# A change to a kernel

A Trainium2 kernel in raw Bass. Each change is traced through the code before it is run; then its result is given, and at the end why.

## The inputs

From the reference program:

~~~python
kernel_name = 'mk_sandwich_d4_jaxref_r8_18dee2'
~~~

The reference program's inputs, by name, type and shape:

~~~text
L0_attn_x: float32 [8, 256, 128]
L0_attn_qkv_w: float32 [128, 384]
L0_attn_qkv_b: float32 [384]
L0_attn_out_w: float32 [128, 128]
L0_attn_out_b: float32 [128]
L0_ffn_sg: float32 [352, 128]
L0_ffn_su: float32 [352, 128]
L0_ffn_sd: float32 [128, 352]
L0_ffn_rg: float32 [7, 352, 128]
L0_ffn_ru: float32 [7, 352, 128]
L0_ffn_rd: float32 [7, 128, 352]
L0_ffn_wr: float32 [7, 128]
L0_ffn_rb: float32 [7]
L1_attn_w_qkv: float32 [128, 384]
L1_attn_w_out: float32 [128, 128]
L1_attn_b_out: float32 [128]
L1_ffn_Wp1: float32 [128, 128]
L1_ffn_bp1: float32 [128]
L1_ffn_Wp2: float32 [128, 8]
L1_ffn_bp2: float32 [8]
L1_ffn_W1: float32 [8, 128, 256]
L1_ffn_b1: float32 [8, 256]
L1_ffn_W2: float32 [8, 256, 128]
L1_ffn_b2: float32 [8, 128]
L1_ffn_Wo: float32 [128, 128]
L1_ffn_bo: float32 [128]
L2_attn_Wq: float32 [128, 1024]
L2_attn_Wk: float32 [128, 256]
L2_attn_Wv: float32 [128, 256]
L2_attn_Wpost: float32 [1024, 128]
L2_ffn_Wp1: float32 [128, 128]
L2_ffn_bp1: float32 [128]
L2_ffn_Wp2: float32 [128, 8]
L2_ffn_bp2: float32 [8]
L2_ffn_W1: float32 [8, 128, 256]
L2_ffn_b1: float32 [8, 256]
L2_ffn_W2: float32 [8, 256, 128]
L2_ffn_b2: float32 [8, 128]
L2_ffn_Wo: float32 [128, 128]
L2_ffn_bo: float32 [128]
L3_attn_Wq: float32 [128, 128]
L3_attn_Wk: float32 [128, 128]
L3_attn_Wv: float32 [128, 128]
L3_attn_Wo: float32 [128, 128]
L3_ffn_centroid: float32 [8, 128]
L3_ffn_Wg: float32 [8, 128, 342]
L3_ffn_bg: float32 [8, 342]
L3_ffn_W1: float32 [8, 128, 342]
L3_ffn_b1: float32 [8, 342]
L3_ffn_W2: float32 [8, 342, 128]
L3_ffn_b2: float32 [8, 128]
~~~

## The kernel

This version passes the check below. Parts that the changes do not touch are left out, as marked.

~~~python
from contextlib import ExitStack
import numpy as np
import concourse.bass as bass
from concourse import mybir
F32 = mybir.dt.float32
F32R = mybir.dt.float32r
U32 = mybir.dt.uint32
I32 = mybir.dt.int32
BF16 = mybir.dt.bfloat16
ALU = mybir.AluOpType
ACT = mybir.ActivationFunctionType
AX = mybir.AxisListType.X
P = 128
SEQS = 8
SEQ = 256
T = SEQ // P
TILES = SEQS * T
NH = 16
NG = 4
# ... lines 20 to 24 left out
D64 = 64
# ... lines 26 to 30 left out
RUN = RT * P
RUNS = TILES // RT
DEPTH = 2
class Signal:
    def __init__(self, sem, per):
        self.sem, self.per = sem, per
    def credit(self, eng):
        eng.sem_inc(self.sem, DEPTH * self.per)
    def at(self, i, c, back=0):
# ... lines 40 to 45 left out
        self.sem, self.sig, self.per, self.n = sem, Signal(sem, per), per, 0
# ... lines 47 to 58 left out
        for part in list(parts):
# ... lines 60 to 95 left out
class Stage:
# ... lines 97 to 101 left out
        self.ps = ctx.enter_context(nc.psum_tensor(f"{name}_banks", [P, 8, BANK], F32))
    def sb(self, name, shape, dt=F32):
        return self.ctx.enter_context(self.nc.sbuf_tensor(f"{self.name}_{name}", shape, dt))
    def sem(self, name):
        self.sems.append(self.nc.alloc_semaphore(name=f"{self.name}_{name}"))
        return self.sems[-1]
# ... lines 108 to 112 left out
class Norm:
# ... lines 114 to 135 left out
    def power(self, nc, pool, i, minus_half):
        pool.wait_ge(self.var_ready.sem, self.var_ready.at(i, 1))
# ... lines 138 to 142 left out
def add_normed(nc, dve, chain, norm, i, x, tile0, f):
    dve.wait_ge(norm.rstd_ready.sem, norm.rstd_ready.at(i, 1))
    for j in range(norm.n):
        last = norm.apply(nc, j, f[:, j, :], f[:, j, :])
# ... lines 147 to 149 left out
        last = nc.vector.tensor_tensor(x[:, tile0 + j, :], x[:, tile0 + j, :], f[:, j, :], ALU.add)
# ... lines 151 to 153 left out
        self.sem, self.n = sem, 0
# ... lines 155 to 159 left out
def attention8(nc, g, layer, key, prefetch=None, background=None):
    causal, rope = layer == 0, layer == 1
    HS = 3 if causal else 4
    S = 2 * HS
# ... lines 164 to 169 left out
    with ExitStack() as ctx:
        st = Stage(nc, ctx, f"a{layer}")
        ps = st.ps
        at = columns(g.w[key], ATT8[layer])
# ... lines 174 to 179 left out
        yT = st.sb("yT", [P, SEQ])
        qk = st.sb("qk", [P, 2 * SEQ])
        rot = st.sb("rot", [P, 2 * SEQ])
        hi = st.sb("hi", [P, 2 * SEQ], F32R)
        lo = st.sb("lo", [P, 2 * SEQ], F32R)
# ... lines 185 to 198 left out
        loaded = g.loaded[key]
# ... lines 200 to 212 left out
        valid = range(SEQS)
# ... lines 214 to 226 left out
        def _(sp):
            if prefetch:
                prefetch(sp)
            def place(i, h):
                sp.wait_ge(mrow_ready, 2 * i + h + 1)
# ... lines 232 to 241 left out
        def _(pool):
# ... lines 243 to 251 left out
            def step(s, u):
                i0, ip, i4 = s, s - 1, s - 5
# ... lines 254 to 259 left out
                if u == (1 if causal else DI) and i0 in valid:
                    pool.wait_ge(in_var, i0 + 1)
# ... lines 262 to 269 left out
                if u == (3 if causal else 4) and ip in valid:
                    if ip >= 1:
                        pool.wait_ge(stack_ps, 4 * ip)
                    for k in range(2):
                        pool.wait_ge(hi_ready, 2 * ip + k + 1)
                        nc.gpsimd.tensor_tensor(lo[:, half(k)], qk[:, half(k)], hi[:, half(k)].bitcast(F32),
                                                ALU.subtract).then_inc(lo_ready, 1)
# ... lines 277 to 285 left out
        def _(dve):
# ... lines 287 to 289 left out
            def operands():
                dve.wait_ge(g.loaded["shared"], 48)
                nc.vector.tensor_copy(spread[:, :, :], g.spread[:, :, :]).then_inc(spread_ready, 1)
                dve.wait_ge(loaded, 16)
                if causal:
                    dve.wait_ge(g.loaded["first"], 32)
# ... lines 296 to 324 left out
            def step(s, u):
                i0, ip, i1, i3, i4 = s, s - 1, s - 2, s - 4, s - 5
# ... lines 327 to 330 left out
                if u == DI and i0 in valid:
                    if causal and i0 % 2 == 0:
                        dve.wait_ge(g.x_loaded[i0 // 2], 16)
                    moments("in", i0, lambda j: x[:, i0 * T + j, :], in_var)
                if u == MQ and ip in valid:
# ... lines 336 to 338 left out
                    if rope:
                        nc.vector.tensor_tensor(qk[:, :], ps[:, 1, :], at["cos"], ALU.mult).then_inc(cos_ready, 1)
# ... lines 341 to 346 left out
                if u == MV and ip in valid and causal:
                    dve.wait_ge(v_ps, ip + 1)
# ... lines 349 to 356 left out
                if u == MQ + 1 and ip in valid and rope:
# ... lines 358 to 360 left out
                    nc.vector.tensor_tensor(rot[:, :], ps[:, 1, :], at["sin"], ALU.mult).then_inc(rot_ready, 1)
                if u == DY and i0 in valid:
                    dve.wait_ge(in_rstd, i0 + 1)
                    if i0 >= 2:
                        dve.wait_ge(yT_ps, i0 - 1)
# ... lines 366 to 404 left out
        def _(act):
            nc.scalar.preload_act_table(ACT.Exp)
            def to_sbuf(i, h, jj):
# ... lines 408 to 411 left out
                nc.scalar.activation(raw[:, 2 * pair(i, h) + jj, :], ps[:, 6, 0:SEQ], ACT.Copy).then_inc(raw_ready, 1)
# ... lines 413 to 418 left out
            def stacked(i, n):
# ... lines 420 to 423 left out
                bank = ps[:, 1 - n % 2, :].rearrange("p (g t) -> p g t", g=2)
                g2 = 2 * (n % 2)
                if n < 2:
                    nc.scalar.activation(QT[i % 3][:, g2:g2 + 2, :], bank, ACT.Copy).then_inc(stack_ready, 1)
# ... lines 428 to 430 left out
            def high(i, k):
# ... lines 432 to 435 left out
                nc.scalar.activation(hi[:, half(k)], qk[:, half(k)], ACT.Copy).then_inc(hi_ready, 1)
            def row(i, h):
# ... lines 438 to 440 left out
                nc.scalar.activation(mrow[h][:, :], ps[0:2 * NG, h, 0:SEQ], ACT.Copy,
                                     scale=-1.0).then_inc(mrow_ready, 1)
            def step(s, u):
# ... lines 444 to 450 left out
                if u == 0 and ip in valid:
                    act.wait_ge(yT_ps, ip + 1)
                    if ip >= 1:
                        act.wait_ge(v_ps, ip)
                        act.wait_ge(rot_ps if rope else qk_ps, ip)
                    nc.scalar.activation(yT[:, :], ps[:, 0, 0:SEQ], ACT.Copy).then_inc(yT_ready, 1)
                if u == 0 and i2 in valid:
                    row(i2, 1)
                if u == MV and ip in valid and rope:
                    act.wait_ge(v_ps, ip + 1)
# ... lines 461 to 464 left out
                    nc.scalar.activation(V[ip % 4][:, :, :, 0:D8],
                                         ps[:, 0, 0:SEQ].rearrange("p (t h d) -> p t h d", t=T, h=NH),
                                         ACT.Copy).then_inc(v_ready, 1)
# ... lines 468 to 476 left out
                if u == MO and i3 in valid:
# ... lines 478 to 480 left out
                    nc.scalar.activation(cxT[:, :], ps[:, 7, 0:SEQ], ACT.Copy).then_inc(cxT_ready, 1)
# ... lines 482 to 485 left out
        def _(pe):
            mm = nc.tensor.matmul
            pe.wait_ge(loaded, 16)
            pe.wait_ge(g.loaded["first"], 32)
# ... lines 490 to 565 left out
            def pick(i, h):
                pe.wait_ge(raw_ready, 4 * i + 2 * h + 2)
                if h == 0 and i == 0:
                    pe.wait_ge(g.loaded["shared"], 48)
# ... lines 570 to 583 left out
            def step(s, u):
# ... lines 585 to 600 left out
                if u == 1 and ip in valid:
                    pe.wait_ge(yT_ready, ip + 1)
                    if i2 in valid:
                        pe.wait_ge(mrow_ready, 2 * i2 + 2)
# ... lines 605 to 610 left out
                    last.then_inc(v_ps, 1)
# ... lines 612 to 624 left out
                if ip in valid:
                    for n in stacks(u):
# ... lines 627 to 633 left out
                        if n == 1:
                            pe.wait_ge(v_ready, ip + 1)
                            if i1 in valid:
                                pe.wait_ge(mrow_ready, 2 * i1 + 1)
# ... lines 638 to 662 left out
            for s in range(SLOTS):
                for u in range(S):
# ... lines 665 to 672 left out
                    elif n and s == SEQS + 1:
                        pe.wait_ge(mrow_ready, 2 * (s - 3) + 2)
# ... lines 675 to 677 left out
def load_experts(eng, layer, src_gu, src_down, w):
    n = ROUTED[layer]
    last_rows = F_EXP[layer] - (FC - 1) * P
    if n < NE:
        eng.dma_start(w["raw_gu"][:, :], src_gu[n, :, :]).then_inc(w["loaded"], 16)
        for c in range(FC):
            r = P if c < FC - 1 else last_rows
            eng.dma_start(w["raw_down"][0:r, c, :], src_down[n, c * P:c * P + r, :]).then_inc(w["loaded"], 16)
    eng.dma_start(w["gu_lo"][:, :, :].bitcast(F32), src_gu[0:n, :, :].rearrange("e p f -> p e f")).then_inc(w["loaded"], 16)
    for c in range(FC):
        r = P if c < FC - 1 else last_rows
        eng.dma_start(w["down"][0:r, :, c, 1, :].bitcast(F32),
                      src_down[0:n, c * P:c * P + r, :].rearrange("e p d -> p e d")).then_inc(w["loaded"], 16)
def expert_weights(nc, ctx, layer):
    n, width = ROUTED[layer], 2 * F_EXP[layer]
    def sb(name, shape, dt=F32R):
        return ctx.enter_context(nc.sbuf_tensor(f"e{layer}_{name}", shape, dt))
# ... lines 695 to 699 left out
    w["loaded"] = ctx.enter_context(nc.semaphore(f"e{layer}_loaded"))
    w["parts"] = 16 + 16 * FC
    return w
MOE = {
# ... lines 704 to 753 left out
def experts(nc, g, layer, key, w, mix=None, bias=None, out=None):
# ... lines 755 to 764 left out
    with ExitStack() as ctx:
        st = Stage(nc, ctx, f"m{layer}")
        ps = st.ps
        at = columns(g.w[key], MOE[layer])
        yrow = [st.sb(f"yrow{k}", [P, TILES, ROW]) for k in range(2)]
        yT = [st.sb(f"yT{k}", [P, RUN]) for k in range(2)]
# ... lines 771 to 821 left out
            bias_hi, bias_lo = (st.sb(f"bias_{k}", [BIAS_ROWS, BIAS // BIAS_ROWS], F32R) for k in ("hi", "lo"))
# ... lines 823 to 832 left out
        loaded = g.loaded[key]
# ... lines 834 to 870 left out
        bank = 4 if by_distance else 7
        logits, ranked = ps[:, bank, 448:480], ps[:, bank, 256:320]
        counted, c2_sum = ps[:, bank, 384:384 + NE], ps[:, bank, 400:400 + NE]
# ... lines 874 to 887 left out
        def tiles(r):
            return slice(r * RT, r * RT + RT)
        @block.sync
        def _(sp):
            if by_distance:
                sp.dma_start(bias_raw[:, :], bias).then_inc(bias_loaded, 16)
                sp.wait_ge(g.bias_zeroed, 16)
                for k, part in enumerate((bias_hi, bias_lo)):
                    sp.wait_ge((bias_high, bias_low)[k], 1)
                    sp.dma_start(g.bias[k:k + 1, :].bitcast(F32), part[:, :].bitcast(F32)).then_inc(bias_placed, 16)
# ... lines 898 to 979 left out
        def _(dve):
            dve.wait_ge(loaded, 16)
            nc.vector.tensor_scalar(region[:, :], at["iota"], float(TOKENS), None, ALU.mult).then_inc(region_ready, 1)
            if by_distance:
                nc.vector.memset(ones_f[:, :], 1.0)
                nc.vector.tensor_tensor(c2[:, 0:NE], at["router"], at["router"], ALU.mult).then_inc(c2_ready, 1)
                nc.vector.tensor_scalar(c2[:, 2 * NE:3 * NE], at["router"], -2.0, None, ALU.mult).then_inc(c2_ready, 1)
# ... lines 987 to 996 left out
            def tables():
# ... lines 998 to 1004 left out
                if by_distance:
                    dve.wait_ge(bias_high, 1)
                    nc.vector.tensor_tensor(bias_lo[:, :], bias_raw[:, :], bias_hi[:, :].bitcast(F32),
                                            ALU.subtract).then_inc(bias_low, 1)
# ... lines 1009 to 1019 left out
            def centred(k, j, r, o):
                t = r * RT + j
                return nc.vector.tensor_scalar(o, x[:, t, :], mv[k][:, t, 0:1], rstd[k][:, t:t + 1], ALU.subtract, ALU.mult)
            def split(e):
# ... lines 1024 to 1028 left out
                nc.vector.tensor_tensor(gu_lo, raw_gu, gu_hi.bitcast(F32), ALU.subtract)
                nc.vector.tensor_tensor(down[:, 0:2, 1, :], raw_full, down[:, 0:2, 0, :].bitcast(F32), ALU.subtract)
                nc.vector.tensor_tensor(down[0:r, 2, 1, :], raw_rest, down[0:r, 2, 0, :].bitcast(F32),
                                        ALU.subtract).then_inc(split_ready, 1)
# ... lines 1033 to 1066 left out
            def scores(r):
# ... lines 1068 to 1077 left out
                logit_bias = c2[:, NE:2 * NE] if by_distance else at["logit_bias"]
# ... lines 1079 to 1100 left out
            def gaps(r):
# ... lines 1102 to 1108 left out
                nc.vector.tensor_tensor(gap[k][:, :], best[:, :, 1], best[:, :, 0], ALU.subtract).then_inc(gap_ready, 1)
            def choices(r):
                k = r % 2
                steps.wait(dve)
                io = at["iota"].rearrange("p (o e) -> p o e", o=1).to_broadcast([P, RT, NE])
# ... lines 1114 to 1152 left out
            def block_table():
# ... lines 1154 to 1161 left out
                io = at["iota"][0:1, :]
# ... lines 1163 to 1175 left out
                then(nc.vector.tensor_tensor(before, number_f[:, :], before, ALU.subtract))
# ... lines 1177 to 1179 left out
            def low_y(i):
# ... lines 1181 to 1183 left out
                nc.vector.tensor_tensor(y_lo[i % 3][:, :], ps[:, 4, 0:P], y_hi[i % 3][:, :].bitcast(F32),
                                        ALU.subtract).then_inc(y_lo_ready, 1)
# ... lines 1186 to 1196 left out
            def low_hT(i):
# ... lines 1198 to 1200 left out
                nc.vector.tensor_tensor(hT_lo[i % 2][:, :, :], ps[:, 5, 0:FC * P].rearrange("p (c t) -> p c t", c=FC),
                                        hT_hi[i % 2][:, :, :].bitcast(F32), ALU.subtract).then_inc(hT_lo_ready, 1)
# ... lines 1203 to 1233 left out
            for n, (kind, r, *_) in enumerate(events):
# ... lines 1235 to 1289 left out
        def _(act):
            nc.scalar.preload_act_table(ACT.Exp if by_distance else ACT.Silu)
            def split(e):
                r = rows_of[2]
                act.wait_ge(w["loaded"], w["parts"] * (1 if by_distance else 2))
                gu_hi, gu_lo, down = weights(e)
                raw_gu, raw_full, raw_rest = raw(e)
                nc.scalar.activation(gu_hi, raw_gu, ACT.Copy)
                nc.scalar.activation(down[:, 0:2, 0, :], raw_full, ACT.Copy)
                nc.scalar.activation(down[0:r, 2, 0, :], raw_rest, ACT.Copy).then_inc(hi_ready, 1)
# ... lines 1300 to 1305 left out
            def high_y(i):
# ... lines 1307 to 1309 left out
                nc.scalar.activation(y_hi[i % 3][:, :], ps[:, 4, 0:P], ACT.Copy).then_inc(y_hi_ready, 1)
# ... lines 1311 to 1315 left out
            def high_hT(i):
# ... lines 1317 to 1319 left out
                nc.scalar.activation(hT_hi[i % 2][:, :, :], ps[:, 5, 0:FC * P].rearrange("p (c t) -> p c t", c=FC),
                                     ACT.Copy).then_inc(hT_hi_ready, 1)
            def results(i):
# ... lines 1323 to 1325 left out
                if kind == "shared":
                    nc.scalar.activation(shared[:, b, :], o, ACT.Copy).then_inc(second_ready, 1)
                elif by_distance:
                    if i >= 2:
                        act.wait_ge(result_ready, i - 1)
                    nc.scalar.activation(second[i % 2][:, :], o, ACT.Copy, scale=yb[b % YB][:, P + 1:P + 2]).then_inc(
                        second_ready, 1)
                else:
                    if b >= RB:
                        act.wait_ge(result_sent[b % RB], 16 * (b // RB))
                    nc.scalar.activation(result[b % RB][:, :], o, ACT.Copy).then_inc(second_ready, 1)
            if by_distance:
                act.wait_ge(bias_loaded, 16)
                nc.scalar.activation(bias_hi[:, :], bias_raw[:, :], ACT.Copy).then_inc(bias_high, 1)
            for kind, r, *_ in events:
                if kind == "c_norm":
# ... lines 1342 to 1344 left out
                    nc.scalar.activation(cyT[:, :], ps[:, 0, :], ACT.Copy).then_inc(c_yT_ready, 1)
                if kind == "c_proj":
                    act.wait_ge(c_qk_ps, r + 1)
                    nc.scalar.activation(cqk[r % 2][:, :, :].rearrange("p (b t) c -> p b (t c)", b=2), ps[:, 2:4, :],
                                         ACT.Copy).then_inc(c_qk_ready, 1)
# ... lines 1350 to 1352 left out
                    nc.scalar.activation(cvT[r % 2][:, :], ps[:, 1, :], ACT.Copy).then_inc(c_v_ready, 1)
# ... lines 1354 to 1361 left out
                if kind == "c_zn":
# ... lines 1363 to 1365 left out
                    nc.scalar.activation(ccT[:, :], ps[:, 5, :], ACT.Copy).then_inc(c_cx_ready, 1)
# ... lines 1367 to 1371 left out
                if kind == "norm":
# ... lines 1373 to 1375 left out
                    nc.scalar.activation(yT[r % 2][:, :], ps[:, 7, :], ACT.Copy).then_inc(yT_ready, 1)
                    act.wait_ge(y_ready, r + 1)
                    nc.scalar.activation(yrow[1][:, tiles(r), 0:P], yrow[0][:, tiles(r), 0:P], ACT.Copy).then_inc(copied, 1)
# ... lines 1379 to 1402 left out
        def _(pe):
            mm = nc.tensor.matmul
            pe.wait_ge(loaded, 16)
            if by_distance:
                pe.wait_ge(g.loaded[mix], 16)
# ... lines 1408 to 1411 left out
            router = c2[:, 2 * NE:3 * NE] if by_distance else at["router"]
            def channel_projections(r):
# ... lines 1414 to 1422 left out
                mm(ps[:, 1, :], cat["wv"], cyT[:, :], start=True, stop=True).then_inc(c_v_ps, 1)
# ... lines 1424 to 1477 left out
            def gate_up(i, e):
# ... lines 1479 to 1483 left out
                for k in range(2):
                    o = ps[:, 2 * (i % 2) + k, 0:width]
                    s = slice(k * width, (k + 1) * width)
# ... lines 1487 to 1502 left out
            def down(i, e):
# ... lines 1504 to 1508 left out
                _, _, part = weights(e)
                for c in range(FC):
                    r = rows_of[c]
                    mm(both, hT_hi[i % 2][0:r, c, :], part[0:r, c, :, :], start=c == 0, stop=False)
                    last = mm(o[:, 0:P], hT_lo[i % 2][0:r, c, :], part[0:r, c, 0, :], start=False,
# ... lines 1514 to 1526 left out
            for kind, r, *_ in events:
# ... lines 1528 to 1542 left out
                if kind == "norm":
                    pe.wait_ge(y_ready, r + 1)
                    if r >= 1:
                        pe.wait_ge(yT_ready, r)
# ... lines 1547 to 1554 left out
                if kind == "router":
                    pe.wait_ge(yT_ready, r + 1)
# ... lines 1557 to 1561 left out
                    for j in range(RT):
                        last = mm(logits[:, j * NE:(j + 1) * NE], yT[r % 2][:, j * P:(j + 1) * P], router, start=True,
# ... lines 1564 to 1592 left out
SEL = [("nav_w", P), ("nav_b", 1), ("choose_w", NE), ("choose_b", NE), ("wo", P), ("bo", P)]
SEL_EXPERT = [("w1", F_SEL), ("w2", F_SEL), ("b1", F_SEL // P), ("b2", 1)]
def columns(tensor, names):
    at, off = {}, 0
    for name, width in names:
        at[name] = tensor[:, off:off + width]
        off += width
    assert off == tensor.shape[1]
    return at
def selected_ffn(nc, g, layer, key, experts_dram, load_next=None):
    x = g.x
    with ExitStack() as ctx:
        st = Stage(nc, ctx, f"f{layer}")
        ps = st.ps
        wb = g.w[key]
        at = columns(wb, SEL)
# ... lines 1609 to 1618 left out
        yT = [st.sb(f"yT{k}", [P, SEQ]) for k in range(2)]
# ... lines 1620 to 1629 left out
        loaded = g.loaded[key]
# ... lines 1631 to 1634 left out
        (in_var, in_rstd, y_ready, yb_ready, yT_ps, yT_ready, h_ps, h_ready, r_ps, r_ready, out_ps, f_ready, out_var,
         out_rstd, shift_ready, t_ready, x_done) = (st.sem(n) for n in (
             "in_var", "in_rstd", "y_ready", "yb_ready", "yT_ps", "yT_ready", "h_ps", "h_ready", "r_ps", "r_ready",
# ... lines 1638 to 1692 left out
        def _(dve):
            dve.wait_ge(loaded, 16)
            nc.vector.tensor_scalar(bo[:, :], at["bo"], 0.3, None, ALU.mult).then_inc(bo_ready, 1)
# ... lines 1696 to 1708 left out
            def normed(i):
# ... lines 1710 to 1713 left out
                for j in range(T):
                    last = nc.vector.tensor_scalar(y[i % 3][:, j, :], x[:, i * T + j, :], mv["in"][:, i, j, 0:1],
                                                   rstd["in"][:, i, j:j + 1], ALU.subtract, ALU.mult)
# ... lines 1717 to 1728 left out
            nc.vector.tensor_scalar(y_last[:, :], x_last[:, :], last_mv[:, 0:1], last_rstd[:, 0:1], ALU.subtract,
# ... lines 1730 to 1733 left out
            steps.after(nc.vector.tensor_tensor(logits[:, :], ps[0:SEQS, 6, 0:NE], at["choose_b"][0:SEQS, :], ALU.add))
# ... lines 1735 to 1761 left out
        def _(act):
            nc.scalar.preload_act_table(ACT.Gelu)
            act.wait_ge(loaded, 16)
            def to_sbuf(i):
# ... lines 1766 to 1768 left out
                nc.scalar.activation(yT[i % 2][:, :], ps[:, i % 2, 0:SEQ], ACT.Copy).then_inc(yT_ready, 1)
            act.wait_ge(y_lastT_ps, 1)
            nc.scalar.activation(y_lastT[:, :], ps[:, 6, 0:SEQS], ACT.Copy).then_inc(y_lastT_ready, 1)
            to_sbuf(0)
            act.wait_ge(nav_ps, 1)
            nc.scalar.activation(nav[:, :], ps[:, 7, 0:SEQS], ACT.Gelu, bias=at["nav_b"]).then_inc(nav_ready, 1)
# ... lines 1775 to 1802 left out
        def _(pe):
            mm = nc.tensor.matmul
            pe.wait_ge(loaded, 16)
            def turned(i):
                pe.wait_ge(y_ready, i + 1)
                if i >= 2:
                    pe.wait_ge(yT_ready, i - 1)
# ... lines 1810 to 1816 left out
            mm(ps[:, 7, 0:SEQS], at["nav_w"], y_lastT[:, :], start=True, stop=True).then_inc(nav_ps, 1)
            pe.wait_ge(nav_ready, 1)
            mm(ps[0:SEQS, 6, 0:NE], nav[:, :], at["choose_w"], start=True, stop=True).then_inc(logit_ps, 1)
            for s in range(SEQS + 1):
                if s in ahead:
                    pe.wait_ge(expert_loaded[s], 16)
                    pe.wait_ge(yT_ready, s + 1)
                    if s >= 2:
                        pe.wait_ge(h_ready, s - 1)
                    for c in range(2):
                        last = mm(ps[:, 2 + s % 2, c * SEQ:(c + 1) * SEQ], ex[s]["w1"][:, c * P:(c + 1) * P], yT[s % 2][:, :],
                                  start=True, stop=True)
                    last.then_inc(h_ps, 1)
                if s - 1 in ahead:
# ... lines 1831 to 1834 left out
                    for j in range(T):
                        last = mm(ps[:, 6 + i % 2, j * P:(j + 1) * P], rT[i % 2][:, j * P:(j + 1) * P], at["wo"], start=True,
# ... lines 1837 to 1848 left out
GQA = [("wq", NH * D64), ("wk", NG * P), ("wv", NG * D64), ("wpost", NH * D64)]
def grouped_attention(nc, g, key):
    SCALE = float(D64) ** -0.5
    COLS = 32
    PAIRS = NH // 2
    S = PAIRS
    x = g.x
    with ExitStack() as ctx:
        st = Stage(nc, ctx, "a2")
        ps = st.ps
# ... lines 1859 to 1865 stand in the diff
        sum_cols = st.sb("sum_cols", [P, NG, COLS])
        rowmax = [st.sb(f"rowmax{k}", [P, T, 2, 2, 2, 2]) for k in range(2)]
        mrow = [st.sb(f"mrow{k}", [2 * HG, SEQ], F32R) for k in range(2)]
        maxima = st.sb("maxima", [P, NG, 2, SEQ], F32R)
        ones_raw = st.sb("ones_raw", [P, P])
        ones_row = st.sb("ones_row", [P, P], F32R)
        probs = [st.sb(f"probs{k}", [P, 2, T, SEQ]) for k in range(4)]
        both = [st.sb(f"both{k}", [P, 2, SEQ]) for k in range(4)]
# ... lines 1874 to 1881 left out
        loaded, constants, maxima_clear = g.loaded[key], st.sem("constants_ready"), st.sem("maxima_clear")
        (in_var, in_rstd, y_ready, yT_ps, yT_ready, q_ps, q_hi, q_lo, k_ps, k_hi, k_lo, v_ps, v_ready) = (
            st.sem(n) for n in ("in_var", "in_rstd", "y_ready", "yT_ps", "yT_ready", "q_ps", "q_hi", "q_lo", "k_ps", "k_hi",
                                "k_lo", "v_ps", "v_ready"))
        (score_ps, rowmax_ready, max_ps, mrow_ready, sT_ps, exp_done, pv_ps, craw_ready, sums_ps, recip_ready, recip_out, factor_ready,
         cx_ready, out_ps, f_ready, out_var, out_rstd, fn_ready, x_done) = (st.sem(n) for n in (
# ... lines 1888 to 1893 stand in the diff
        SLOTS = SEQS + 5
        BANK_Q, BANK_K = (0, 1, 1, 0), (1, 1)
        block = ctx.enter_context(nc.Block())
        def halves(bank):
            return ps[:, bank, :].rearrange("p (h t) -> p h t", h=2)
        @block.sync
        def _(sp):
            def place(i, k):
                sp.wait_ge(mrow_ready, 2 * i + k + 1)
# ... lines 1903 to 1906 left out
                for h in range(2):
                    sp.dma_start(maxima[D64 * h:D64 * h + 1, 2 * k:2 * k + 2, :, :].bitcast(F32),
                                 mrow[k][HG * h:HG * h + HG, :].bitcast(F32)).then_inc(mrow_placed[k], 16)
            def spread(i):
# ... lines 1911 to 1916 left out
                for k in range(HG):
                    n, h = k // 2, k % 2
                    sp.dma_start(factor[D64 * h:D64 * h + D64, :, n, :],
                                 recip_rows[i % 2, k:k + 1, :, :].to_broadcast([D64, NG, SEQ])).then_inc(factor_ready, 16)
# ... lines 1921 to 1928 left out
        def _(pool):
# ... lines 1930 to 1937 left out
            def step(s, u):
                i0, i4 = s, s - 5
                if s - 3 in valid:
                    key_halves(s - 3, u)
                if u == 1 and i0 in valid:
                    pool.wait_ge(in_var, i0 + 1)
                    nc.gpsimd.tensor_tensor(rstd["in"][:, i0, :], var["in"][:, i0, :], g.minus_half[:, 0:T],
# ... lines 1945 to 1958 left out
        def _(dve):
# ... lines 1960 to 1965 left out
            nc.vector.memset(ones_raw[D64:D64 + 1, :], 1.0).then_inc(constants, 1)
# ... lines 1967 to 1979 left out
            def low_q(i, n):
# ... lines 1981 to 1983 left out
                o = Q["hi"][i % 3][:, 2 * n:2 * n + 2, :].bitcast(F32)
                nc.vector.tensor_tensor(Q["lo"][i % 3][:, 2 * n:2 * n + 2, :], halves(BANK_Q[n]), o,
                                        ALU.subtract).then_inc(q_lo, 1)
            def low_k(i, n):
                dve.wait_ge(k_hi, 2 * i + n + 1)
                o = K["hi"][i % 3][:, 2 * n:2 * n + 2, :].bitcast(F32)
                nc.vector.tensor_tensor(K["lo"][i % 3][:, 2 * n:2 * n + 2, :], halves(BANK_K[n]), o,
                                        ALU.subtract).then_inc(k_lo, 1)
            def normalised(i, n):
                if n == 0:
                    dve.wait_ge(factor_ready, 16 * HG * (i + 1))
                    dve.wait_ge(craw_ready, NG * i + NG)
                c = craw[i % 2][:, 2 * n:2 * n + 2, :]
# ... lines 1997 to 2002 stand in the diff
                        dve.wait_ge(x_done, i4 - 1)
                    nc.vector.tensor_tensor(f[i4 % 2][:, :, :], ps[:, 1, 0:SEQ].rearrange("p (t d) -> p t d", t=T),
                                            y[i4 % 6][:, :, :], ALU.add).then_inc(f_ready, 1)
                    dve.wait_ge(f_ready, i4 + 1)
                    moments("out", i4, lambda j: f[i4 % 2][:, j, :], out_var)
                if u == 2 and ip in valid:
# ... lines 2009 to 2017 left out
                if u == 6 and ip in valid:
                    dve.wait_ge(v_ps, ip + 1)
# ... lines 2020 to 2026 left out
            def step(s, u):
                i0, i1, i3, i4 = s, s - 2, s - 4, s - 5
# ... lines 2029 to 2036 left out
                if u == 0 and i0 in valid:
                    moments("in", i0, lambda j: x[:, i0 * T + j, :], in_var)
# ... lines 2039 to 2041 left out
                        dve.wait_ge(recip_out, 16 * HG * i3)
                    nc.vector.reciprocal(recip[:, :], ps[:, 7, 0:SEQ]).then_inc(recip_ready, 1)
                if u == 2 and i0 in valid:
                    dve.wait_ge(in_rstd, i0 + 1)
                    if i0 >= 6:
                        dve.wait_ge(f_ready, i0 - 5)
                    for j in range(T):
# ... lines 2049 to 2054 stand in the diff
                        last = nc.vector.tensor_scalar(f[i4 % 2][:, j, :], f[i4 % 2][:, j, :], mv["out"][:, i4, j, 0:1],
                                                       rstd["out"][:, i4, j:j + 1], ALU.subtract, ALU.mult)
                    last.then_inc(fn_ready, 1)
            for s in range(SLOTS):
                for u in range(S):
                    step(s, u)
# ... lines 2061 to 2066 stand in the diff
                    act.wait_ge(sT_ps, S * (i - 2))
                nc.scalar.activation(Q["hi"][i % 3][:, 2 * n:2 * n + 2, :], halves(BANK_Q[n]), ACT.Copy).then_inc(q_hi, 1)
            def high_k(i, n):
                act.wait_ge(k_ps, 2 * i + n + 1)
                nc.scalar.activation(K["hi"][i % 3][:, 2 * n:2 * n + 2, :], halves(BANK_K[n]), ACT.Copy).then_inc(k_hi, 1)
            def row(i, k):
                act.wait_ge(max_ps, 2 * i + k + 1)
                if i >= 1:
                    act.wait_ge(mrow_placed[k], 32 * i)
                nc.scalar.activation(mrow[k][:, :], ps[0:2 * HG, 0, 0:SEQ], ACT.Copy, scale=-1.0).then_inc(mrow_ready, 1)
            def finished(s, u):
                ip, i1, i2 = s - 1, s - 2, s - 3
                if u == 1 and ip in valid:
                    act.wait_ge(yT_ps, ip + 1)
                    if i2 in valid:
# ... lines 2082 to 2088 stand in the diff
                    row(i1, 0)
                if ip in valid:
                    if u == 2:
                        high_q(ip, 0)
                        high_q(ip, 1)
                    if u == 3:
                        high_q(ip, 2)
# ... lines 2096 to 2100 left out
            def to_sbuf(i, j):
# ... lines 2102 to 2104 left out
                nc.scalar.activation(craw[i % 2][:, 2 * j:2 * j + 2, :], ps[:, 6, :].rearrange("p (n q) -> p n q", n=2),
                                     ACT.Copy).then_inc(craw_ready, 1)
# ... lines 2107 to 2124 left out
        def _(pe):
            mm = nc.tensor.matmul
            pe.wait_ge(loaded, 16)
            pe.wait_ge(constants, 3)
            pe.wait_ge(maxima_clear, 1)
            def maxima_scores(i, u):
# ... lines 2131 to 2136 left out
                for t in range(T):
                    for h in range(2):
                        rows = slice(D64 * h, D64 * h + D64)
                        last = mm(ps[:, 2 + h, t * SEQ:(t + 1) * SEQ], Q["hi"][p][rows, u, t * P:(t + 1) * P],
                                  K["hi"][p][rows, j, :], start=True, stop=True)
                last.then_inc(score_ps, 1)
            def scores(i, u):
# ... lines 2144 to 2148 left out
                for h in range(2):
                    r = slice(D64 * h, D64 * h + D64)
                    mm(halves(4 + h), ones_row[r, :], maxima[r, j, n:n + 1, :].to_broadcast([D64, T, SEQ]),
                       start=True, stop=False)
                for kt in range(T):
                    keys = slice(kt * P, (kt + 1) * P)
                    for k_part, q_part in (("hi", "hi"), ("hi", "lo"), ("lo", "hi")):
                        for h in range(2):
                            rows = slice(D64 * h, D64 * h + D64)
                            last = mm(ps[:, 4 + h, kt * SEQ:(kt + 1) * SEQ], K[k_part][p][rows, j, keys],
                                      Q[q_part][p][rows, u, :], start=False, stop=k_part == "lo" and kt == T - 1)
                last.then_inc(sT_ps, 1)
            def values(i, j):
# ... lines 2162 to 2166 left out
                for n in range(2):
                    for kt in range(T):
                        for h in range(2):
                            last = mm(ps[h * D64:(h + 1) * D64, 6, n * SEQ:(n + 1) * SEQ], V[i % 3][:, kt, j, :],
# ... lines 2171 to 2180 left out
                        last = mm(ps[k * COLS:(k + 1) * COLS, 7, 0:SEQ], sum_cols[:, j, :], both[(2 * j + n) % 4][:, h, :],
                                  start=j == 0, stop=j == NG - 1)
                last.then_inc(sums_ps, 1)
            def row_maxima(i, k):
                pe.wait_ge(rowmax_ready, S * i + 4 * k + 4)
                for t in range(T):
# ... lines 2187 to 2204 stand in the diff
                    for pair in range(PAIRS):
                        last = mm(ps[:, 1, t * P:(t + 1) * P], craw[i % 2][:, pair, t * P:(t + 1) * P],
                                  at["wpost"][:, pair * P:(pair + 1) * P], start=pair == 0, stop=pair == PAIRS - 1)
                last.then_inc(out_ps, 1)
            def step(s, u):
                ip, i1, i2, i3, i4 = s - 1, s - 2, s - 3, s - 4, s - 5
# ... lines 2211 to 2218 left out
                if u == 0:
                    if i2 in valid:
                        pe.wait_ge(mrow_ready, 2 * i2 + 1)
                    if ip in valid:
                        pe.wait_ge(y_ready, ip + 1)
                        if ip >= 1:
                            pe.wait_ge(v_ready, ip)
                        for t in range(T):
                            last = nc.tensor.transpose(ps[:, 0, SEQ + t * P:SEQ + (t + 1) * P], y[ip % 6][:, t, :],
                                                       g.ident[:, :])
                        last.then_inc(yT_ps, 1)
# ... lines 2230 to 2236 stand in the diff
                    if ip >= 1:
                        pe.wait_ge(k_lo, 2 * ip)
                    if i4 in valid:
                        pe.wait_ge(f_ready, i4 + 1)
                    project_q(ip, 1)
                if u == 4 and i1 in valid:
                    if i1 >= 1:
                        pe.wait_ge(mrow_ready, 2 * i1)
# ... lines 2245 to 2259 left out
                    post(i3)
                if u == 5:
                    if ip in valid:
                        pe.wait_ge(k_lo, 2 * ip + 1)
                        project_k(ip, 1)
                        pe.wait_ge(q_lo, NG * ip + 4)
# ... lines 2266 to 2273 stand in the diff
                    step(s, u)
ATT8 = {
    0: [("wqk", 2 * P), ("wv", P), ("wo", P), ("vb", P), ("ob", P), ("qkb", 2)],
    1: [("wqk", 2 * P), ("wrot", 2 * P), ("wv", P), ("wo", P), ("ob", P), ("cos", 2 * SEQ), ("sin", 2 * SEQ)],
}
class Globals:
    pass
def program(nc, a, out_dram):
    g = Globals()
    with ExitStack() as ctx:
        def sb(name, shape, dt=F32):
            return ctx.enter_context(nc.sbuf_tensor(name, shape, dt))
# ... lines 2286 to 2299 left out
        def sb_early(name):
            return before_ffn1.enter_context(nc.sbuf_tensor(name, a[name.removeprefix("w_")].shape, F32))
        g.spread, g.masks, g.pick = sb_early("spread"), sb_early("masks"), sb_early("pick")
        g.w |= {k: sb_early(f"w_{k}") for k in early[:-1]}
        g.loaded = {k: ctx.enter_context(nc.semaphore(f"loaded_{k}")) for k in early + late + ("shared", "first")}
        g.x_loaded = [ctx.enter_context(nc.semaphore(f"x_loaded{k}")) for k in range(SEQS // 2)]
        first = before_ffn1.enter_context(ExitStack())
        w0 = expert_weights(nc, first, 0)
        def load_small(sp, names):
            for k in names:
                sp.dma_start(g.w[k][:, :], a[k]).then_inc(g.loaded[k], 16)
        def load_x(sp, k):
            tiles = slice(2 * T * k, 2 * T * k + 2 * T)
# ... lines 2313 to 2326 left out
        def load_rest(sp):
            sp.dma_start(g.ident[:, :], a["ident"]).then_inc(g.loaded["first"], 16)
            sp.dma_start(g.ones_rows[:, :], a["ones_rows"]).then_inc(g.loaded["first"], 16)
            sp.dma_start(g.w["att0"][:, :], a["att0"]).then_inc(g.loaded["att0"], 16)
            load_x(sp, 1)
            sp.dma_start(g.spread[:, :, :], a["spread"]).then_inc(g.loaded["shared"], 16)
            sp.dma_start(g.masks[:, :, :], a["masks"]).then_inc(g.loaded["shared"], 16)
            sp.dma_start(g.pick[:, :], a["pick"]).then_inc(g.loaded["shared"], 16)
# ... lines 2335 to 2338 left out
        def fill(layer):
            return lambda sp, part: fill_rows(sp, g, layer, part, g.fill_parts, g.filled[layer])
        attention8(nc, g, 0, "att0", prefetch=load_rest, background=fill(0))
        experts(nc, g, 0, "moe0", w0)
        first.close()
        attention8(nc, g, 1, "att1", background=fill(3))
        before_ffn1.close()
        g.w |= {k: sb(f"w_{k}", a[k].shape) for k in late}
# ... lines 2347 to 2356 left out
def packed(inputs):
    f32 = lambda k: np.asarray(inputs[k], np.float32)
    rows = lambda v: np.broadcast_to(v, (P, v.shape[-1]))
    cols = lambda v: v.reshape(-1, P).T
# ... lines 2361 to 2364 left out
    for first, places in parts:
        for blk in range(NG):
            for j in range(NG):
                for d in range(D8):
                    for at in places:
                        spread[(4 * j + blk) * D8 + d, first + blk, 32 * j + at + d] = 1.0
# ... lines 2371 to 2382 left out
    a["att0"] = np.hstack([f32("L0_attn_qkv_w"), f32("L0_attn_out_w"), rows(f32("L0_attn_qkv_b")[2 * P:]),
                           rows(f32("L0_attn_out_b")), cols(f32("L0_attn_qkv_b")[:2 * P])])
# ... lines 2385 to 2388 left out
    cos = np.tile(np.cos(np.vstack([angles, angles])), (NH, 2)).astype(np.float32)
    sin = np.tile(sign * np.sin(np.vstack([angles, angles])), (NH, 2)).astype(np.float32)
    turned = qkv1[:, :2 * P].reshape(P, 2 * NH, 2, D8 // 2)[:, :, ::-1].reshape(P, 2 * P)
    a["att1"] = np.hstack([qkv1[:, :2 * P], turned, qkv1[:, 2 * P:], f32("L1_attn_w_out"), rows(f32("L1_attn_b_out")),
                           cos, sin])
    for k in (1, 2):
        c = lambda n: f32(f"L{k}_ffn_{n}")
        a[f"ffn{k}"] = np.hstack([c("Wp1"), cols(c("bp1")), c("Wp2"), rows(c("bp2")), c("Wo"), rows(c("bo"))])
# ... lines 2397 to 2399 left out
    wk = f32("L2_attn_Wk").reshape(P, NG, 1, D64)
    post = f32("L2_attn_Wpost").reshape(NH // 2, P, P).transpose(1, 0, 2).reshape(P, NH * D64)
    a["att2"] = np.hstack([f32("L2_attn_Wq"), np.broadcast_to(wk, (P, NG, 2, D64)).reshape(P, NG * P),
# ... lines 2403 to 2432 left out
~~~

## The check

Each version is built for the chip and then run in the instruction-level simulator with its race detector on. The run must end, and the outputs must be finite and agree with the reference within bounds. A version can fail by a data race, a semaphore race, a deadlock, NaN or inf, wrong values, a read of memory that it has not written, or a refusal by the build. The simulator fills memory that was never written with NaN and refuses most reads of bytes that still belong to an earlier tile.

## Change 1, to the kernel above

~~~diff
--- before.py
+++ after.py
@@ -1859,7 +1859,9 @@
         at = columns(g.w[key], GQA)
         y = [st.sb(f"y{k}", [P, T, P]) for k in range(6)]
         f = [st.sb(f"f{k}", [P, T, P]) for k in range(2)]
-        yT = st.sb("yT", [P, SEQ])
+        yT_hi, yT_lo = (st.sb(f"yT_{part}", [P, SEQ], F32R) for part in ("hi", "lo"))
+        W_QKV = NH * D64 + NG * P + NG * D64
+        w_hi, w_lo = (st.sb(f"w_{part}", [P, W_QKV], F32R) for part in ("hi", "lo"))
         Q = {part: [st.sb(f"q_{part}{k}", [P, PAIRS, SEQ], F32R) for k in range(3)] for part in ("hi", "lo")}
         K = {part: [st.sb(f"k_{part}{k}", [P, NG, SEQ], F32R) for k in range(3)] for part in ("hi", "lo")}
         V = [st.sb(f"V{k}", [P, T, NG, D64]) for k in range(3)]
@@ -1888,6 +1890,7 @@
              "score_ps", "rowmax_ready", "max_ps", "mrow_ready", "sT_ps", "exp_done", "pv_ps", "craw_ready", "sums_ps",
              "recip_ready", "recip_out", "factor_ready", "cx_ready", "out_ps", "f_ready", "out_var", "out_rstd", "fn_ready", "x_done"))
         both_ready = st.sem("both_ready")
+        w_high, w_split, yT_low = (st.sem(n) for n in ("w_high", "w_split", "yT_low"))
         mrow_placed = [st.sem(f"mrow_placed{k}") for k in range(2)]
         steps = Count(st.sem("dve_steps"))
         valid = range(SEQS)
@@ -1997,6 +2000,12 @@
                 nc.vector.tensor_tensor(c, c, factor[:, n, :, :], ALU.mult).then_inc(cx_ready, 1)
             def finished(s, u):
                 ip, i3, i4 = s - 1, s - 4, s - 5
+                if u == 1 and ip in valid:
+                    dve.wait_ge(yT_ready, ip + 1)
+                    if ip >= 1:
+                        dve.wait_ge(v_ps, ip)
+                    nc.vector.tensor_tensor(yT_lo[:, :], ps[:, 0, SEQ:2 * SEQ], yT_hi[:, :].bitcast(F32),
+                                            ALU.subtract).then_inc(yT_low, 1)
                 if u == 1 and i4 in valid:
                     dve.wait_ge(out_ps, i4 + 1)
                     if i4 >= 2:
@@ -2049,6 +2058,10 @@
                         last = nc.vector.tensor_scalar(y[i0 % 6][:, j, :], x[:, i0 * T + j, :], mv["in"][:, i0, j, 0:1],
                                                        rstd["in"][:, i0, j:j + 1], ALU.subtract, ALU.mult)
                     last.then_inc(y_ready, 1)
+                    if i0 == 0:
+                        dve.wait_ge(w_high, 1)
+                        nc.vector.tensor_tensor(w_lo[:, :], g.w[key][:, 0:W_QKV], w_hi[:, :].bitcast(F32),
+                                                ALU.subtract).then_inc(w_split, 1)
                 if u == 3 and i4 in valid:
                     dve.wait_ge(out_rstd, i4 + 1)
                     for j in range(T):
@@ -2061,6 +2074,8 @@
         @block.scalar
         def _(act):
             nc.scalar.preload_act_table(ACT.Exp)
+            act.wait_ge(loaded, 16)
+            nc.scalar.activation(w_hi[:, :], g.w[key][:, 0:W_QKV], ACT.Copy).then_inc(w_high, 1)
             def high_q(i, n):
                 act.wait_ge(q_ps, NG * i + n + 1)
                 if n == 0 and i >= 3:
@@ -2082,7 +2097,7 @@
                         act.wait_ge(max_ps, 2 * i2 + 2)
                     if ip >= 1:
                         act.wait_ge(v_ps, ip)
-                    nc.scalar.activation(yT[:, :], ps[:, 0, SEQ:2 * SEQ], ACT.Copy).then_inc(yT_ready, 1)
+                    nc.scalar.activation(yT_hi[:, :], ps[:, 0, SEQ:2 * SEQ], ACT.Copy).then_inc(yT_ready, 1)
                 if u == 1 and i2 in valid:
                     row(i2, 1)
                 if u == 5 and i1 in valid:
@@ -2187,18 +2202,18 @@
                     last = nc.tensor.transpose(ps[0:2 * HG, 0, t * P:(t + 1) * P],
                                                rowmax[i % 2][:, t, k, :, :, :].rearrange("p h j n -> p (h j n)"), g.ident[:, :])
                 last.then_inc(max_ps, 1)
+            K_AT, V_AT = NH * D64, NH * D64 + NG * P
+            THREE = ((w_hi, yT_hi), (w_hi, yT_lo), (w_lo, yT_hi))
+            def project(bank, first):
+                for h in range(2):
+                    cols = slice(first + h * P, first + (h + 1) * P)
+                    for n, (w_, y_) in enumerate(THREE):
+                        last = mm(ps[:, bank, h * SEQ:(h + 1) * SEQ], w_[:, cols], y_[:, :], start=n == 0, stop=n == 2)
+                return last
             def project_q(i, n):
-                for h in range(2):
-                    o = 2 * n + h
-                    last = mm(ps[:, BANK_Q[n], h * SEQ:(h + 1) * SEQ], at["wq"][:, o * P:(o + 1) * P], yT[:, :],
-                              start=True, stop=True)
-                last.then_inc(q_ps, 1)
+                project(BANK_Q[n], 2 * n * P).then_inc(q_ps, 1)
             def project_k(i, n):
-                for h in range(2):
-                    o = 2 * n + h
-                    last = mm(ps[:, BANK_K[n], h * SEQ:(h + 1) * SEQ], at["wk"][:, o * P:(o + 1) * P], yT[:, :],
-                              start=True, stop=True)
-                last.then_inc(k_ps, 1)
+                project(BANK_K[n], K_AT + 2 * n * P).then_inc(k_ps, 1)
             def post(i):
                 pe.wait_ge(cx_ready, NG * i + NG)
                 for t in range(T):
@@ -2230,7 +2245,9 @@
                     if i2 in valid:
                         row_maxima(i2, 1)
                 if u == 1 and ip in valid:
-                    pe.wait_ge(yT_ready, ip + 1)
+                    pe.wait_ge(yT_low, ip + 1)
+                    if ip == 0:
+                        pe.wait_ge(w_split, 1)
                     if i2 in valid:
                         pe.wait_ge(mrow_ready, 2 * i2 + 2)
                     project_q(ip, 0)
@@ -2266,8 +2283,9 @@
                         if i1 in valid:
                             pe.wait_ge(mrow_ready, 2 * i1 + 1)
                         for t in range(T):
-                            last = mm(ps[:, 0, t * SEQ:(t + 1) * SEQ], yT[:, t * P:(t + 1) * P], at["wv"],
-                                      start=True, stop=True)
+                            for n, (w_, y_) in enumerate(THREE):
+                                last = mm(ps[:, 0, t * SEQ:(t + 1) * SEQ], y_[:, t * P:(t + 1) * P], w_[:, V_AT:W_QKV],
+                                          start=n == 0, stop=n == 2)
                         last.then_inc(v_ps, 1)
             for s in range(SLOTS):
                 for u in range(S):
~~~

### Trace

1. Hunks in order.
   - Buffers: `yT` [P,256] becomes `yT_hi` and `yT_lo`; `w_hi` and `w_lo` [P,1792] are new, all F32R.
   - Semaphores `w_high`, `w_split`, `yT_low` are new.
   - DVE `finished`, u == 1: subtracts `yT_hi` from bank 0, columns 256:512, into `yT_lo`.
   - DVE `step`, u == 2, i0 == 0: writes `w_lo`.
   - ACT prologue: waits `loaded`, writes `w_hi`.
   - ACT u == 1: the yT copy now targets `yT_hi`.
   - PE: `project` issues three matmuls per half, replacing the bodies of `project_q` and `project_k`.
   - PE u == 1: waits `yT_low` instead of `yT_ready`, and `w_split` once.
   - PE V projection: three matmuls per t.

2. Shapes. W_QKV = 1024 + 512 + 256 = 1792. `K_AT` = 1024 and `V_AT` = 1536, matching the `GQA` order wq, wk, wv. For n = 3, `first` = 768 and the last half ends at 1024. For K with n = 1, `first` = 1280 and the end is 1536. V uses 1536:1792, which is 256 columns. Every slice agrees with the old `at[...]` slice.

3. Space. The growth is 2 × 7168 + 1024 = 15360 B per partition. The printed Q buffers take 48 KiB, K 24, probs 16, both 8, maxima 8, y and f 8, V 6. Lines 1874 to 1881 and the resident allocations are left out, so no total can be formed. No overflow is shown.

4. Operand legality. ACT writes F32R from SBUF and PSUM, from PSUM as `high_q` does. DVE writes F32R with one PSUM input and one SBUF input, as `low_q` does, so the limit of one PSUM tensor input holds. `w_lo` has two SBUF inputs, both starting at partition 0. Both matmul operands are F32R, as in `scores`. Outputs are 256 fp32 columns, within one bank.

5. Does `start=n == 0` on half 1 spoil half 0? The Trainium skill's PSUM page says `first_mm` clears bits, not data, over the whole 2 KiB bank. Half 0 has issued all three products before half 1 begins, so its sum is complete. The V loop finishes t = 0 before t = 1 in the same way. The products hi·hi, hi·lo and lo·hi form the split sum, and only lo·lo is dropped.

6. First reads of the weights. ACT waits `loaded` 16, writes `w_hi` and raises `w_high` to 1. DVE at s = 0, u = 2 waits for that and raises `w_split`. PE first projects at s = 1 (ip = 0) after `pe.wait_ge(w_split, 1)`. Both halves are written by then, and the DVE wait also orders `w_hi` for PE.

7. Reuse of yT buffers. At s = 2, ip = 1: ACT waits `v_ps` 1 before overwriting `yT_hi`. V is the last PE reader of ip = 0, at u == 5. The old DVE read of `yT_hi` precedes `yT_low` = 1, which PE awaited before that V. DVE waits `v_ps` 1 before overwriting `yT_lo`. At ip = 7 the waits are `v_ps` 7 and `yT_low` 8, and increments come once per ip, reaching 8. The counts close.

8. Deadlock? DVE at (s,1) waits for ACT at (s,1), which waits `yT_ps` and `max_ps` from PE at (s,0). PE at (s,1) then waits DVE. This runs forward, with the same shape as PE projecting at u = 1 and ACT running `high_q` at u = 2. The order of `finished` against the score work inside each step is left out. The printed lines contain no cycle.

9. Bank 0 against PE. At s = 3, ip = 2, i2 = 0: PE at u = 0 transposes into columns 256:512 and issues `row_maxima(0, 1)` into columns 0:256, partitions 0 to 7. ACT waits `max_ps` 2 before the yT copy, so those writes are done before `yT_ready` = 3. PE's next bank-0 write is `project_q(2, 0)`, behind `yT_low` 3 and `mrow_ready` 2. PE is kept away from both readers.

10. Bank 0 between ACT and DVE at the same trip. ACT runs `nc.scalar.activation(yT_hi[:, :], ps[:, 0, SEQ:2 * SEQ], ...)` and raises `yT_ready` to 3. Its next printed instruction is `row(i2, 1)`, that is `row(0, 1)`. That waits `max_ps` 2, already met, and `mrow_placed[k]` only for i >= 1. It then reads `ps[0:2 * HG, 0, 0:SEQ]`: bank 0, partitions 0 to 7.
    DVE, released by the same `yT_ready` 3, reads `ps[:, 0, SEQ:2 * SEQ]`: bank 0, all partitions. Does a line order the two? `row` waits for nothing that DVE raises after its subtraction, and DVE does not wait `mrow_ready`. PE waits for both only afterwards.
    The columns are disjoint and both accesses are reads, so no byte is raced. The bank × quadrant (bank 0, partitions 0 to 31) is nevertheless shared. The PSUM page states that two engines in one bank × quadrant at once raise `PSUM_COLLISION`, ScalarE read with VectorE read included, also at disjoint columns, and that colliding reads return wrong data.

11. How often does it arise? Both ip = s - 1 and i2 = s - 3 must be valid, so s = 3 to 8, six trips. For s = 1 and 2 there is no `row(i2, 1)`. Before the change DVE did not read this region, and ACT took the copy and the row one after the other. The old `act.wait_ge(max_ps, 2 * i2 + 2)` already kept ACT from reading yT while PE wrote other columns of bank 0, so bank-level separation was being kept there.

12. Weighing. Weights, counts, accumulation and buffer reuse close in steps 4 to 9. Space and intra-step order rest partly on unseen lines. The one open item is step 10: the new DVE read of bank 0 and ACT's `row(i2, 1)` read start from the same event with no order between them. It is expected to be reported as a PSUM bank conflict first at s = 3. The doubt is whether the detector counts two reads; if it does not, the printed lines point to a pass.

Verdict before the run: it fails with a data race (chance of passing: 47 in 100).

### Result

The version failed with a data race.

~~~text
PsumBankConflict: PSUM bank conflict (core 0): DVE READ(a2_banks) and the earlier Activation READ(a2_banks) both use PSUM bank 0, partitions 0-31, and nothing orders them: the earlier instruction is Activation instruction #681 and engine DVE is only synchronized with Activation instructions through #680.
Prior Instruction I-12955 : ACT Activation wait:S[a2_max_ps]>=2 out=[dt.float32r@a2_mrow1_set:[[256, 8], [1, 256]]] in=[dt.float32@a2_banks_set:[[4096, 8], [1, 256]], 0, -1, 0] func=ActivationFunctionType.Copy  update:S[a2_mrow_ready]++1
Current Instruction I-12448 : DVE TensorTensor wait:S[a2_v_ps]>=2 out=[dt.float32r@a2_yT_lo_set:[[256, 128], [1, 256]]] in=[dt.float32@a2_banks_set+256:[[4096, 128], [1, 256]], dt.float32@a2_yT_hi_set:[[256, 128], [1, 256]]] op=AluOpType.subtract  update:S[a2_yT_low]++1
~~~

## Trying a fix

Step 10 found it. The later DVE `TensorTensor` (waiting `a2_v_ps` 2) is the `yT_lo` subtraction for ip = 2. Activation #681 is `row(0, 1)`, waiting `a2_max_ps` 2; DVE is synchronized only through #680, the `yT_hi` copy. Running the row before that copy supplies the order.

~~~diff
--- before.py
+++ after.py
@@ -2092,4 +2092,6 @@
             def finished(s, u):
                 ip, i1, i2 = s - 1, s - 2, s - 3
+                if u == 1 and i2 in valid:
+                    row(i2, 1)
                 if u == 1 and ip in valid:
                     act.wait_ge(yT_ps, ip + 1)
@@ -2099,6 +2101,4 @@
                         act.wait_ge(v_ps, ip)
                     nc.scalar.activation(yT_hi[:, :], ps[:, 0, SEQ:2 * SEQ], ACT.Copy).then_inc(yT_ready, 1)
-                if u == 1 and i2 in valid:
-                    row(i2, 1)
                 if u == 5 and i1 in valid:
                     row(i1, 0)
~~~

`yT_ready` now follows both bank 0 reads on ACT, so the DVE wait covers the row. Counts stay equal, and `row` still waits for its PE writes through `max_ps`. The copy now also sits behind `mrow_placed[1]`, but PE already needed that row before projecting. Left-out SP order and later slots, which the first fault may have hidden, remain the risk. Chance of passing: 85 in 100.

The patched version passed the check.

The run confirms that the repaired order passes the check; the patched version was not run on a chip. The patch cures the fault: `yT_ready` is raised after both ACT reads of bank 0, and the split projections stay whole. It gives up the overlap of the row read with the DVE subtraction, and from i2 = 1 the copy sits behind `mrow_placed[1]`. The SP order was a guess at left-out lines, marked as a risk.

## Why change 1 failed

The rule comes from the message, and the PSUM page of the Trainium skill agrees: two engines may not use one PSUM bank and 32-partition quadrant unordered, even when both read.

Before the change ACT's own queue kept the yT copy and the row read apart. PE's `pe.wait_ge(mrow_ready, 2 * i2 + 2)` stood before `project_q(ip, 0)`, so what that projection released came after the row read. The new subtraction starts before that projection, where this wait does not protect it.

A run on the chip could go wrong: the skill page reports that overlapping ScalarE and VectorE reads of one bank and quadrant raise `PSUM_COLLISION`, and that colliding reads mostly return wrong data. Whether these two overlap in time on a chip is not run.

The trace in hindsight. The forecast was right, though it left 47 in 100 for a pass. Step 10 decided it: it saw that DVE "does not wait `mrow_ready`", and compared bank and quadrant instead of columns. Step 11's range recounts correctly: ip = s - 1 and i2 = s - 3 are both valid for s = 3 to 8, six trips.

Step 11 says that before the change DVE did not read this region, but `low_q` reads `halves(BANK_Q[n])`, the whole of bank 0 for n = 0 and 3. What is new is a DVE read of that bank beside ACT's row read; the forecast does not rest on the clause. The doubt in step 12, whether two reads count, is settled by the message. Step 3's space total and step 8's order within a DVE step rested on left-out lines; the build and the patched version, which keeps those buffers and the place of the subtraction, close both for this check.

To carry over. When a change gives a second engine an access to a PSUM bank released by the first engine's semaphore, check every access to that bank and quadrant that the first engine issues after the increment; two reads, and accesses at disjoint columns, also need an order.
